# A change to a kernel

A Trainium2 kernel in raw Bass. Each change is traced through the code before it is run; then its result is given, and at the end why.

## The inputs

From the reference program:

~~~python
kernel_name = 'mk_decoder_postln_d1_seqx_r8_bb0b5a'
~~~

The reference program's inputs, by name, type and shape:

~~~text
x: float32 [16, 128, 128]
ctx_1024: float32 [16, 128, 128]
L0_attn_Wq: float32 [128, 128]
L0_attn_bq: float32 [128]
L0_attn_Wk: float32 [128, 128]
L0_attn_bk: float32 [128]
L0_attn_Wv: float32 [128, 128]
L0_attn_bv: float32 [128]
L0_attn_Wo: float32 [128, 128]
L0_attn_bo: float32 [128]
L0_attn_Weq: float32 [128, 128]
L0_attn_beq: float32 [128]
L0_attn_Wek: float32 [128, 128]
L0_attn_bek: float32 [128]
L0_attn_amp_w: float32 [16, 128]
L0_attn_amp_b: float32 [16]
L0_attn_ph_w: float32 [16, 128]
L0_attn_ph_b: float32 [16]
L0_attn_mix_w: float32 [16, 8, 8]
L0_attn_mix_b: float32 [16, 8]
L0_attn_ln_g: float32 [128]
L0_attn_ln_b: float32 [128]
L0_xattn_Wq: float32 [128, 128]
L0_xattn_bq: float32 [128]
L0_xattn_Wk: float32 [128, 128]
L0_xattn_bk: float32 [128]
L0_xattn_Wv: float32 [128, 128]
L0_xattn_bv: float32 [128]
L0_xattn_Wo: float32 [128, 128]
L0_xattn_bo: float32 [128]
L0_ffn_gate_w: float32 [16, 128]
L0_ffn_w1: float32 [16, 128, 64]
L0_ffn_w3: float32 [16, 128, 64]
L0_ffn_w2: float32 [16, 64, 128]
~~~

## The kernel

This version passes the check below. Parts that the changes do not touch are left out, as marked.

~~~python
import math
from contextlib import ExitStack
import concourse.bass as bass
from concourse import mybir
F32 = mybir.dt.float32
BF16 = mybir.dt.bfloat16
U8 = mybir.dt.uint8
ACT = mybir.ActivationFunctionType
ALU = mybir.AluOpType
AX = mybir.AxisListType
NB = 16
S = 128
D = 128
# ... lines 14 to 19 left out
SCALE = 1.0 / math.sqrt(HD)
# ... lines 21 to 24 left out
NG = H // GH
# ... lines 26 to 34 left out
class Batch:
    def __init__(self, pair, par):
        self.pair, self.par = pair, par
        self.n = pair * 2 + par
    def back(self, lag):
        p = self.par - lag
        return Batch(self.pair + p // 2, p % 2)
    @property
    def live(self):
        return not isinstance(self.n, int) or 0 <= self.n < NB
class Batch2(Batch):
# ... lines 46 to 48 left out
    def back(self, lag):
        k = self.buf - lag
        return Batch2(self.quad + k // 4, k % 4)
def slot_batch(n):
    return Batch2(n // 4, n % 4)
# ... lines 54 to 56 left out
def build(nc, a, k, out):
    with ExitStack() as ctx:
        def sb(name, shape, dt=F32):
            return ctx.enter_context(nc.sbuf_tensor(name, shape, dt))
        def sem(name):
            return ctx.enter_context(nc.semaphore(name))
# ... lines 63 to 87 left out
        ln_g = sb("ln_g", [128, D])
# ... lines 89 to 96 left out
        xl_all = sb("xl_all", [128, NB, D])
# ... lines 98 to 101 left out
        minus_half = sb("minus_half", [128, NB])
        eps_col = sb("eps_col", [128, 1])
# ... lines 104 to 121 left out
        shift = sb("shift", [128, 2, GH], BF16)
        top = sb("top", [128, 2, H], BF16)
        top_t = sb("top_t", [128, 2, S], BF16)
        prob = [sb(f"prob{p}", [128, GH, S]) for p in range(2)]
        prob_t = [sb(f"prob_t{p}", [128, GH, S]) for p in range(2)]
        prob2 = prob + prob_t
        pvs = sb("pvs", [128, NG, S])
        rden = sb("rden", [128, H])
# ... lines 130 to 136 stand in the diff
        rstd = sb("rstd", [128, 2])
        rt = vsz[:].rearrange("p b n -> p (b n)")[:, 0:8 * NB * NE].rearrange("p (a b e) -> p a b e", a=8, b=NB)
        r8 = sb("r8", [128, NB, 8])
        rsm = sb("rsm", [128, 4, NB])
        s3 = sb("s3", [128, NB, 3, NE], BF16)
        st = sb("st", [128, NB * S], BF16)
        scratch = stk[0][:].rearrange("p a h u t -> p (a h u t)").bitcast(F32)
        sg = [scratch[:, TC * p:TC * p + TC] for p in range(2)]
# ... lines 145 to 152 left out
        x1 = x_tok
# ... lines 154 to 173 left out
        class Layer:
            def __init__(self, n, kinds, spills):
# ... lines 176 to 200 left out
                self.o_tok = sem(f"o_tok{n}")
                self.normed = sem(f"normed{n}")
                self.norm_step = sem(f"norm_step{n}")
                self.o_t = sem(f"o_t{n}")
                self.o_t_ev = sem(f"o_t_ev{n}")
                self.o_out = sem(f"o_out{n}")
                self.tail = sem(f"tail{n}")
                self.var_eps = sem(f"var_eps{n}")
# ... lines 209 to 215 stand in the diff
        v2_mm = sem("v2_mm")
        v2_ready = sem("v2_ready")
        xb2 = sem("xb2")
        turn2 = sem("turn2")
        turn2_ev = sem("turn2_ev")
        sel_ready = sem("sel_ready")
        route_mm = sem("route_mm")
        route = sem("route")
# ... lines 224 to 246 left out
        def _(sp):
# ... lines 248 to 269 left out
            def spill(L, b):
                sp.wait_ge(L.low, b.n + 1)
                if L is L1:
                    sp.dma_start(scr1[bass.ds(b.n, 1)].rearrange("b a c p u t -> p (b a c) u t"),
                                 parts[b.par][:].rearrange("p a c u t -> p (a c) u t")).then_inc(L.spilled[b.par], 16)
                else:
                    sp.dma_start(scr2[bass.ds(b.n, 1)].rearrange("b a c p t -> p (b a c) t"),
                                 parts[b.par][:, :, :, 0, :].rearrange("p a c t -> p (a c) t")
                                 ).then_inc(L.spilled[b.par], 16)
            def stack(L, b):
# ... lines 280 to 290 left out
                if L is L1:
                    src = scr1[bass.ds(b.n, 1)].rearrange("b a c (f h) u t -> a (b c) f (h u t)", h=H)
                    dst = stk[b.par][:].rearrange("p a h u t -> p a (h u t)")
                else:
                    src = scr2[bass.ds(b.n, 1)].rearrange("b a c (f h) t -> a (b c) f (h t)", h=H)
# ... lines 296 to 305 left out
            def pair1(p):
                for par in range(2):
                    b = Batch(p, par)
                    if b.back(-1).live:
                        spill(L1, b.back(-1))
                    if isinstance(p, int) and p == 0:
                        sp.wait_ge(zeroed[par], 1)
                    stack(L1, b)
            spill(L1, Batch(0, 0))
            pair1(0)
            load_ffn()
            with sp.Fori(1, NB // 2 - 1) as p:
                pair1(p)
            pair1(NB // 2 - 1)
# ... lines 320 to 327 left out
            with sp.Fori(1, 3) as q:
                quad2(q)
            quad2(3)
            with sp.Fori(0, NCH) as c:
                sp.wait_ge(ftail, c * FT + FT)
                sp.dma_start(out[bass.ds(c * 4, 4)].rearrange("b t d -> t b d"), fout[:]).then_inc(stored, 16)
            sp.wait_ge(stored, 16 * NCH)
        @block.gpsimd
        def _(pool):
# ... lines 337 to 343 left out
            rows(row_in[:, D:2 * D], a["L0_attn_mix_b"].rearrange("h o -> (h o)"))
            rows(row_in[:, 2 * D:2 * D + H], a["L0_attn_amp_b"])
            rows(row_in[:, 2 * D + H:VSZ], a["L0_attn_ph_b"])
            rows(bo1[:], a["L0_attn_bo"])
            rows(ln_g[:], a["L0_attn_ln_g"])
            rows(ln_b[:], a["L0_attn_ln_b"])
            rows(bv2[:], a["L0_xattn_bv"])
            rows(bo2[:], a["L0_xattn_bo"])
# ... lines 352 to 357 stand in the diff
                pool.wait_ge(L.high, b.n + 1)
                if not isinstance(b.n, int) or b.n >= 1:
                    pool.wait_ge(L.low, b.n)
                pool.tensor_tensor(rest[:, :, L.kinds, :], pf[:, :, L.kinds, :], parts[b.par][:, :, 0, L.kinds, :],
                                   ALU.subtract).then_inc(L.rest, 1)
            def lowest(L, b):
                pool.wait_ge(L.mid, b.n + 1)
                with nc.allow_low_precision(reason="the third of three parts"):
                    pool.tensor_tensor(parts[b.par][:, :, 2, L.kinds, :], rest[:, :, L.kinds, :],
                                       parts[b.par][:, :, 1, L.kinds, :], ALU.subtract).then_inc(L.low, 1)
            def mix_values(b):
# ... lines 369 to 372 left out
                row = vsz[:, bass.ds(b.n, 1), :].rearrange("p b n -> p (b n)")
                val = row[:, 0:D]
                sup = row[:, D:2 * D].rearrange("p (h f) -> p h f", f=HD)
                c1 = coef[:, 0, bass.ds(b.n, 1), :].rearrange("p b h -> p (b h)").unsqueeze(2)
                c2 = coef[:, 1, bass.ds(b.n, 1), :].rearrange("p b h -> p (b h)").unsqueeze(2)
                ma = mixa[:].rearrange("p (h f) -> p h f", f=HD)
                mb = mixb[:].rearrange("p (h f) -> p h f", f=HD)
                pool.tensor_tensor(ma, sup, c1.broadcast_to([128, H, HD]), ALU.mult).then_inc(L1.v_step, 1)
                pool.tensor_tensor(mb[:, :, 1:HD], sup[:, :, 0:HD - 1], c2.broadcast_to([128, H, HD - 1]),
                                   ALU.mult).then_inc(L1.v_step, 1)
                pool.tensor_tensor(mb[:, :, 0:1], sup[:, :, HD - 1:HD], c2, ALU.mult).then_inc(L1.v_step, 1)
                pool.wait_ge(L1.v_step, b.n * 4 + 3)
                pool.tensor_tensor(mixc[:], mixa[:], mixb[:], ALU.add).then_inc(L1.v_step, 1)
# ... lines 386 to 399 stand in the diff
                                   ALU.pow).then_inc(L.rstd, 1)
# ... lines 401 to 413 stand in the diff
                for par in range(2):
                    slot1(p, par)
            for par in range(2):
                remainder(L1, Batch(0, par))
                lowest(L1, Batch(0, par))
            remainder(L1, Batch(1, 0))
            slot1(0, 0)
            pool.wait_ge(in_rows, 9 * 16)
            pool.wait_ge(in_x0, 16)
            pool.wait_ge(in_x, 3 * 16)
            pool.tensor_tensor(xb_all[:], x_tok[:], bo1[:].unsqueeze(1).broadcast_to([128, NB, D]),
                               ALU.add).then_inc(pool_set, 1)
            pool.tensor_tensor(xl_all[:], x_tok[:], ln_b[:].unsqueeze(1).broadcast_to([128, NB, D]),
# ... lines 427 to 433 stand in the diff
                pool.wait_ge(x1_out, hi)
                pool.tensor_tensor(xb_all[:, lo:hi, :], x1[:, lo:hi, :],
                                   bo2[:].unsqueeze(1).broadcast_to([128, hi - lo, D]), ALU.add).then_inc(xb2, 1)
            def values2(b):
                if isinstance(b.n, int) and b.n < 2:
                    pool.wait_ge(L1.pv, NG * NB)
                    pool.wait_ge(v2_ready, 4)
                else:
                    pool.wait_ge(L2.pv, NG * b.n - NG)
                pool.tensor_copy(vmix[b.par][:, :, 0, :],
                                 v2_all[:, bass.ds(b.n, 1), :].rearrange("p b (h f) -> p (b h) f", f=HD)
                                 ).then_inc(L2.v_ready, 1)
            def slot2(b):
                if b.back(5).live:
                    power(L2, b.back(5), 0, 4, 1, TAIL2)
                if b.back(-3).live:
                    remainder(L2, b.back(-3))
                if b.back(1).live:
                    values2(b.back(1))
                if b.back(-3).live:
                    lowest(L2, b.back(-3))
# ... lines 455 to 457 left out
            slot1(7, 0)
            pool.wait_ge(L1.low, NB)
            first_parts2(0)
            slot1(7, 1)
            residual_bias(0, 8)
            first_parts2(1)
            slot1(8, 0)
            first_parts2(2)
            slot1(8, 1)
            slot2(slot_batch(0))
            slot1(9, 0)
            slot2(slot_batch(1))
# ... lines 470 to 477 stand in the diff
                    slot2(Batch2(q, 0).back(-i4))
            for n in range(13, NB + 5):
                slot2(slot_batch(n))
            with pool.Fori(0, NCH) as c:
                pool.wait_ge(ftail, c * FT + 6)
                pool.tensor_tensor(frstd[:], fveps[:], minus_half[:, 0:4], ALU.pow).then_inc(frs, 1)
        @block.tensor
        def _(pe):
            def project(L, b, decayed):
# ... lines 487 to 492 left out
                xt = x_t[:, bass.ds(b.n * S, S)]
# ... lines 494 to 499 left out
                else:
                    pe.matmul(bank[6][:, 0:128], xw_t[:, 0, :], xt, start=True, stop=True)
                    m = pe.matmul(bank[6][:, 128:256], xw_t[:, 1, :], c_t[:, bass.ds(b.n * S, S)],
# ... lines 503 to 587 left out
            def to_tokens(L, b, steps, read):
                pe.wait_ge(L.pv_ev, b.n + 1)
                if not isinstance(b.n, int) or b.n >= 1:
                    pe.wait_ge(L.tail, b.n * steps - steps + read)
                elif L is L2:
                    pe.wait_ge(L1.tail, (NB - 1) * TAIL1 + 1)
# ... lines 594 to 602 left out
            def unit1(bb, g):
                if g == 2 and bb.back(-3).live:
                    project(L1, bb.back(-3), True)
                b = bb.back(1)
                if b.live:
                    score(b, g)
                for lag, stage in ((1, subtract_max), (2, turn)):
                    ub, ug = unit_back(b, g, lag)
                    if ub.live:
                        stage(ub, ug)
                ub, ug = unit_back(b, g, 3)
                if ub.live:
                    weigh(L1, ub, ug)
                if g == 3 and bb.back(2).live:
                    to_tokens(L1, bb.back(2), TAIL1, 1)
                if g == 1 and bb.back(3).live:
                    turn_out(L1, bb.back(3))
                if g == 2 and bb.back(3).live:
                    out_product(L1, bb.back(3), wo_t[:])
            def slot1(p, par):
                for g in range(NG):
                    unit1(Batch(p, par), g)
            def pair1(p):
                for par in range(2):
                    slot1(p, par)
            def unit2(bb, g):
                if g == 0 and bb.back(-3).live:
                    project(L2, bb.back(-3), False)
                sb_, sg_ = unit_back(bb.back(1), g, -2)
                if sb_.live:
                    score2(sb_, sg_)
                tb = bb.back(2)
                if tb.live:
                    score_t(tb, g)
                wb, wg = unit_back(tb, g, 2)
                if wb.live:
                    weigh(L2, wb, wg)
                if g == 1 and bb.back(4).live:
                    turn_out(L2, bb.back(4))
                if g == 2 and bb.back(4).live:
                    out_product(L2, bb.back(4), xw_t[:, 3, :])
                if g == 2 and bb.back(1).live:
                    turn_top(bb.back(1))
                if g == 3 and bb.back(3).live:
                    to_tokens(L2, bb.back(3), TAIL2, 1)
            def slot2(bb):
                for g in range(NG):
                    unit2(bb, g)
# ... lines 651 to 666 left out
            project(L1, Batch(0, 0), True)
# ... lines 668 to 675 left out
            project(L1, Batch(0, 1), True)
# ... lines 677 to 684 left out
            project(L1, Batch(1, 0), True)
            pe.wait_ge(dve_set, DV_WALL)
            pe.wait_ge(act_set, 4)
            for b in range(NB):
# ... lines 689 to 692 left out
                if b == 7:
                    project(L1, Batch(1, 1), True)
# ... lines 695 to 712 left out
            def begin2(n, g):
# ... lines 714 to 717 left out
                if (n, g) == (13, 2):
                    pe.wait_ge(v2_ready, 1)
                    pe.wait_ge(x1_out, 4)
                    turn_chunk(x1, 0, 6, turn1)
# ... lines 722 to 729 left out
            def turn_x1(c):
                pe.wait_ge(x1_out, 4 * c + 4)
                if c >= 2:
                    pe.wait_ge(turn1_ev, c)
                turn_chunk(x1, c, 1, turn1)
# ... lines 735 to 745 left out
            def route_first(n):
                if n == 12:
                    pe.wait_ge(turn1_ev, 4)
                    pe.wait_ge(L2.tail, 4 * TAIL2)
                    turn_chunk(x2, 0, 1, turn2)
                if n == 13:
                    pe.wait_ge(turn2_ev, 1)
                    pe.wait_ge(L2.tail, 8 * TAIL2)
# ... lines 754 to 759 left out
            slot1(0, 1)
            pair1(1)
            with pe.Fori(2, 6) as p:
                pair1(p)
            slot1(6, 0)
            for n in range(13, NB + 1):
                for g in range(NG):
                    unit1(Batch(n // 2, n % 2), g)
                    begin2(n, g)
            for n in range(NB + 1, NB + 3):
                for g in range(NG):
                    unit1(Batch(n // 2, n % 2), g)
# ... lines 772 to 775 left out
                    unit2(slot_batch(n - NB - 1), g)
# ... lines 777 to 782 left out
            slot2(slot_batch(2))
            slot2(slot_batch(3))
            turn_x1(3)
            with pe.Fori(1, 3) as q:
                for i4 in range(4):
                    slot2(Batch2(q, i4))
            for n in range(12, NB + 3):
                slot2(slot_batch(n))
# ... lines 791 to 796 left out
            def up(c, kk):
                u = c * KC + kk
                late = not isinstance(u, int) or u >= 2
                xt = x_t[:, bass.ds(c * TC, TC)]
# ... lines 801 to 809 left out
                pe.matmul(bank[4 + kk % 2][:], sel[:, kk, :], st[:, bass.ds(c * TC, TC)], start=True, stop=True
# ... lines 811 to 830 left out
            def route_second(c, kk):
                if (c, kk) == (0, 0):
                    slot2(slot_batch(NB + 3))
                if (c, kk) == (0, 2):
                    pe.wait_ge(L2.tail, NB * TAIL2)
# ... lines 836 to 847 left out
            with pe.Fori(2, NCH) as c:
# ... lines 849 to 851 left out
        def _(act):
# ... lines 853 to 857 left out
            def take_projection(L, b, decayed):
# ... lines 859 to 863 left out
                act.activation(pf[:, 0, 0, :], bank[6][:, 0:128], ACT.Identity, bias=bias_q[:, layer:layer + 1],
                               scale=SCALE).then_inc(L.proj_ev, 1)
                col = 2 if decayed else 5
                act.activation(pf[:, 1, 0, :], bank[6][:, at:at + 128], ACT.Identity,
                               bias=bias_t[:, col:col + 1]).then_inc(L.proj_ev, 1)
# ... lines 869 to 911 left out
                    act.wait_ge(L.o_tok, b.n)
                elif L is L2:
                    act.wait_ge(L1.o_tok, NB)
                act.copy(pvs[:].rearrange("p g t -> p (g t)"), bank[4 + b.par][:]).then_inc(L.pv_ev, 1)
            def take_out(L, b):
                act.wait_ge(L.o_t, b.n + 1)
                if not isinstance(b.n, int) or b.n >= 1:
                    act.wait_ge(L.o_out, b.n)
# ... lines 920 to 925 stand in the diff
                b = bb.back(1)
                for lag, stage in ((1, exponent), (2, take_turned)):
                    ub, ug = unit_back(b, g, lag)
                    if ub.live:
                        stage(L1, ub, ug)
                if g == 3 and bb.back(-3).live:
                    high(L1, bb.back(-3), True)
                if g == 2 and bb.back(2).live:
                    take_pv(L1, bb.back(2))
                if g == 0 and bb.back(-2).live:
# ... lines 936 to 941 stand in the diff
            def pair1(p):
                for par in range(2):
                    slot1(p, par)
            def unit2(bb, g):
                if g == 3 and bb.back(1).live:
                    take_top(bb.back(1))
                if bb.back(2).live:
                    exponent2(bb.back(2), g)
                if g == 0 and bb.back(-3).live:
                    take_projection(L2, bb.back(-3), False)
                if isinstance(bb.n, int) and (bb.n, g) == (15, 0):
                    route_exponent(0, NB // 2, 2)
                if g == 1 and bb.back(-3).live:
                    high(L2, bb.back(-3), False)
                if g == 1 and bb.back(4).live:
                    take_out(L2, bb.back(4))
                if g == 2 and bb.back(3).live:
                    take_pv(L2, bb.back(3))
                if g == 3 and bb.back(-3).live:
                    middle(L2, bb.back(-3))
            def slot2(bb):
                for g in range(NG):
                    unit2(bb, g)
# ... lines 965 to 972 left out
            for par in range(2):
                take_projection(L1, Batch(0, par), True)
                high(L1, Batch(0, par), True)
                take_x(1 + par)
                middle(L1, Batch(0, par))
            take_x(3)
            take_projection(L1, Batch(1, 0), True)
            high(L1, Batch(1, 0), True)
            slot1(0, 0)
            act.wait_ge(dve_set, DV_WALL + NB)
            act.activation(ph_t[:, 0], vsz[:, :, 2 * D:2 * D + H], ACT.Tanh, scale=0.5).then_inc(gate_step, 1)
            act.activation(ph_t[:, 1], vsz[:, :, 2 * D + H:VSZ], ACT.Tanh).then_inc(gate_step, 1)
            act.wait_ge(gate_step, 2)
            act.activation(ph_t[:, 3], ph_t[:, 1], ACT.Abs, scale=math.pi / 2).then_inc(gate_step, 1)
            act.activation(ph_t[:, 2], ph_t[:, 1], ACT.Sin, scale=math.pi / 2).then_inc(gate_step, 1)
            act.wait_ge(gate_step, 4)
            act.activation(ph_t[:, 4], ph_t[:, 3], ACT.Sin, scale=-1.0, bias=half_pi[:, 0:1]).then_inc(gate_step, 1)
# ... lines 990 to 1014 left out
            def route_exponent(lo, hi, steps):
                act.wait_ge(route, steps)
                act.activation(rt[:, 1, lo:hi, :], rt[:, 0, lo:hi, :], ACT.Exp).then_inc(route_exp, 1)
            def route_first(n):
                if n in (12, 13):
                    take_chunk(n - 12, 1, turn2, turn2_ev)
                if n == 17:
# ... lines 1022 to 1028 stand in the diff
                for g in range(NG):
                    unit1(Batch(n // 2, n % 2), g)
                    begin2(n, g)
            for n in range(NB + 1, NB + 3):
                for g in range(NG):
# ... lines 1034 to 1041 stand in the diff
                    slot2(Batch2(q, i4))
            for n in range(12, NB + 3):
                slot2(slot_batch(n))
                route_first(n)
            def gate(c, kk):
                u = c * KC + kk
                act.wait_ge(gate_mm, u + 1)
                if not isinstance(u, int) or u >= 2:
                    act.wait_ge(glu, u - 1)
                act.activation(sg[kk % 2], bank[kk % 2][:], ACT.Silu).then_inc(silu, 1)
            for kk in range(KC):
                gate(0, kk)
                if kk == 0:
                    slot2(slot_batch(NB + 3))
# ... lines 1056 to 1062 left out
            with act.Fori(2, NCH) as c:
# ... lines 1064 to 1066 left out
        def _(dve):
            made = [0]
            def step(ins):
# ... lines 1070 to 1076 left out
            def entangled(b):
# ... lines 1078 to 1081 left out
                dve.tensor_scalar(pf[:, 0, 1, :], bank[6][:, 128:256], bias_t[:, 1:2], SCALE * ENT, ALU.add, ALU.mult
                                  ).then_inc(L1.ent_ev, 1)
                dve.tensor_scalar(pf[:, 1, 1, :], bank[6][:, 384:512], bias_t[:, 3:4], None, ALU.add
                                  ).then_inc(L1.ent_ev, 1)
            dve.memset(stk[0][:].rearrange("p a h u t -> p (a h u t)").bitcast(F32), 0.0).then_inc(zeroed[0], 1)
            step(dve.memset(half_pi[:], math.pi / 2))
            dve.memset(top_t[:].rearrange("p a t -> p (a t)").bitcast(F32), 0.0).then_inc(zeroed[2], 1)
            dve.wait_ge(in_bias, 7 * 16)
            n = step(dve.tensor_copy(bias_perm[:].rearrange("r (f h) -> r f h", h=H),
# ... lines 1091 to 1093 left out
            for i in range(4):
                n = step(dve.tensor_copy(wqk1[:, i // 2, i % 2, :, :],
# ... lines 1096 to 1098 left out
            step(dve.tensor_copy(bias_t[:, 0:6], bank[3][:, 128:134]))
            n = step(dve.tensor_copy(bias_t[:, 6:7], bank[3][:, 141:142]))
            after(n)
            step(dve.tensor_scalar(bias_q[:, 0:1], bias_t[:, 0:1], SCALE, None, ALU.mult))
            n = step(dve.tensor_scalar(bias_q[:, 1:2], bias_t[:, 4:5], SCALE, None, ALU.mult))
            assert n == DV_COLS
            dve.wait_ge(in_small, 5 * 16)
            n = step(dve.tensor_tensor(mix_bd_n[:], mix_n[:].unsqueeze(1).broadcast_to([128, H, HD]),
                                       head_mask[:].unsqueeze(2).broadcast_to([128, H, HD]), ALU.mult))
            assert n == DV_MIX
            step(dve.memset(st[:], 0.0))
            n = step(dve.memset(bv_cols[:], 1.0))
            after(n)
            step(dve.tensor_scalar(bv_cols[:], bv_cols[:], bias_t[:, 6:7], None, ALU.mult))
            entangled(Batch(0, 0))
            dve.wait_ge(in_const, 16)
            step(dve.tensor_scalar(neg_ident[:], ident[:], -1.0, None, ALU.mult))
            step(dve.tensor_copy(ident_bf[:], ident[:]))
            dve.wait_ge(pe_set, PE_W - 1)
            step(dve.tensor_copy(wall[:, 0:D], bank[1][:, 0:128]))
            step(dve.tensor_copy(wo_t[:], bank[1][:, 128:256]))
            for i in range(2):
                step(dve.tensor_copy(xw_t[:, i, :].rearrange("p (f h) -> p f h", h=H),
                                     bank[1][:, 256 + 128 * i:384 + 128 * i].rearrange("p (h f) -> p f h", f=HD)))
            dve.wait_ge(pe_set, PE_W)
            step(dve.tensor_copy(xw_t[:, 2:4, :].rearrange("p a n -> p (a n)"), bank[2][:, 0:256]))
            step(dve.tensor_copy(wall[:, 2 * D:VSZ], bank[2][:, 256:288]))
            step(dve.tensor_copy(gate_t[:], bank[2][:, 288:304]))
            dve.wait_ge(pe_set, PE_MIX)
            n = step(dve.tensor_copy(mix_bd[:], bank[3][:, 0:128]))
            assert n == DV_SUP
            entangled(Batch(0, 1))
            dve.wait_ge(in_rows, 9 * 16)
            step(dve.tensor_copy(row_bias[:, 0:D], row_in[:, 0:D]))
            step(dve.tensor_copy(row_bias[:, 2 * D:VSZ], row_in[:, 2 * D:VSZ]))
            dve.wait_ge(pe_set, PE_SUP)
            step(dve.tensor_copy(wall[:, D:2 * D], bank[0][:, 0:128]))
            n = step(dve.tensor_tensor(row_bias[:, D:2 * D], bank[0][:, 128:256], row_in[:, D:2 * D], ALU.add))
            assert n == DV_WALL
            entangled(Batch(1, 0))
            after(n)
            for b in range(NB):
                dve.wait_ge(pe_set, PE_VSZ + b + 1)
                n = step(dve.tensor_tensor(vsz[:, b, :], bank[b % 4][:, 0:VSZ], row_bias[:], ALU.add))
                if b == 8:
                    entangled(Batch(1, 1))
            dve.wait_ge(act_set, 8)
            for p in range(2):
                n = step(dve.memset(bank[4 + p][:], 0.0))
            assert n == DV_END
            def mixing_factors():
                dve.wait_ge(gate_step, 5)
                dve.tensor_scalar(ph_t[:, 5], ph_t[:, 0], SUP / 2, SUP / 2, ALU.mult, ALU.add).then_inc(gate_step, 1)
                dve.tensor_tensor(ph_t[:, 3], ph_t[:, 2], ph_t[:, 2], ALU.mult).then_inc(gate_step, 1)
                dve.wait_ge(gate_step, 7)
                dve.tensor_tensor(ph_t[:, 4], ph_t[:, 2], ph_t[:, 4], ALU.mult).then_inc(gate_step, 1)
                dve.tensor_scalar(ph_t[:, 3], ph_t[:, 3], -2.0, 1.0, ALU.mult, ALU.add).then_inc(gate_step, 1)
                dve.wait_ge(gate_step, 9)
                dve.tensor_tensor(ph_t[:, 1], ph_t[:, 4], ph_t[:, 5], ALU.mult).then_inc(gate_step, 1)
                dve.tensor_tensor(coef[:, 0], ph_t[:, 3], ph_t[:, 5], ALU.mult).then_inc(gate_step, 1)
                dve.wait_ge(gate_step, 11)
                dve.tensor_scalar(coef[:, 1], ph_t[:, 1], 2.0, None, ALU.mult).then_inc(gate_step, 1)
            def pick(L, b, g):
# ... lines 1162 to 1166 left out
                dve.tensor_tensor(decayed_e[:, g % 2], bank[2][:].rearrange("p (h t) -> p h t", h=GH),
                                  decay[:].unsqueeze(1).broadcast_to([128, GH, S]), ALU.mult).then_inc(L.picked, 1)
            def maximum(b, g):
# ... lines 1170 to 1174 left out
                with nc.allow_low_precision(reason="the shift cancels"):
                    for j in range(GH):
                        m = dve.tensor_tensor_reduce(
                            out=bank[g % 2][:, 128 * j:128 * j + 128], in0=bank[g % 2][:, 128 * j:128 * j + 128],
                            in1=decayed_e[:, g % 2, j, :], scale=1.0, scalar=-3.0e38, op0=ALU.add, op1=ALU.max,
# ... lines 1180 to 1189 left out
            def divide(L, b):
# ... lines 1191 to 1198 left out
                dve.tensor_tensor(attn_o[:].rearrange("p (h f) -> p h f", f=HD), o[:, :, 0:HD],
                                  rden[:].unsqueeze(2).broadcast_to([128, H, HD]), ALU.mult).then_inc(L.normed, 1)
            def moments(L, b, which, src, steps, first):
                dve.wait_ge(L.tail, b.n * steps + first)
                dve.bn_stats(stats[:, which, :], src).then_inc(L.tail, 1)
                dve.wait_ge(L.tail, b.n * steps + first + 1)
                carry()
                dve.bn_aggr(mv[:, which, :], stats[:, which, :]).then_inc(L.tail, 1)
                dve.wait_ge(L.tail, b.n * steps + first + 2)
                dve.tensor_scalar(veps[:, which:which + 1], mv[:, which, 1:2], EPS, None, ALU.add
                                  ).then_inc(L.tail, 1)
            def residual(L, b, steps):
                dve.wait_ge(L.o_out, b.n + 1)
                if not isinstance(b.n, int) or b.n >= 1:
                    dve.wait_ge(L.tail, b.n * steps)
                dve.tensor_tensor(res[:], bank[7][:, 128:256],
                                  xb_all[:, bass.ds(b.n, 1), :].rearrange("p b n -> p (b n)"),
                                  ALU.add).then_inc(L.tail, 1)
            def norm_out(L, b, which, src, dst, steps, need):
                dve.wait_ge(L.rstd, need)
# ... lines 1219 to 1253 stand in the diff
                dve.reciprocal(rden[:], o[:, :, HD:HD + 1].rearrange("p h r -> p (h r)")).then_inc(L1.norm_step, 1)
            def normalise(b):
                o = bank[7][:].rearrange("p (h r) -> p h r", r=32)
                dve.wait_ge(L1.norm_step, b.n + 1)
                if not isinstance(b.n, int) or b.n >= 1:
                    dve.wait_ge(L1.o_t, b.n)
                dve.tensor_tensor(attn_o[:].rearrange("p (h f) -> p h f", f=HD), o[:, :, 0:HD],
# ... lines 1261 to 1295 stand in the diff
            def pair1(p):
                for par in range(2):
                    slot1(p, par)
            def unit2(bb, g):
                n = bb.n if isinstance(bb.n, int) else None
                if g == 3 and bb.back(4).live:
                    residual(L2, bb.back(4), TAIL2)
                sb_, sg_ = unit_back(bb.back(1), g, -2)
                if sb_.live:
                    maximum2(sb_, sg_)
                if g == 0 and bb.back(4).live:
                    divide(L2, bb.back(4))
                if g == 1 and bb.back(5).live:
                    c = bb.back(5)
                    norm_out(L2, c, 0, res[:], x2, TAIL2, c.n + 1)
                if g == 3 and bb.back(4).live:
                    moments(L2, bb.back(4), 0, res[:], TAIL2, 1)
                if n in (15, 16):
                    route_stage(NG * (n - 15) + g, 0, NB // 2, 1)
            def slot2(bb):
                for g in range(NG):
                    unit2(bb, g)
            def values(c):
                dve.wait_ge(v2_mm, c + 1)
                dve.tensor_tensor(v2_all[:, 4 * c:4 * c + 4, :],
                                  bank[6][:].rearrange("p (b n) -> p b n", b=4),
                                  bv2[:].unsqueeze(1).broadcast_to([128, 4, D]), ALU.add).then_inc(v2_ready, 1)
            dve.wait_ge(in_feat, 16)
# ... lines 1324 to 1330 stand in the diff
                for g in range(NG):
                    unit1(n // 2, n % 2, g)
                    if (n, g) == (13, 0):
# ... lines 1334 to 1340 stand in the diff
            done = [0]
            def rstep(ins):
                done[0] += 1
                ins.then_inc(route, 1)
                dve.wait_ge(route, done[0])
            def route_stage(n, lo, hi, at):
                def by_expert(t):
                    return t.unsqueeze(2).broadcast_to([128, hi - lo, NE])
                r = [rt[:, i, lo:hi, :] for i in range(8)]
                q = [rsm[:, i, lo:hi] for i in range(4)]
                if n == 0:
# ... lines 1352 to 1354 left out
                    rstep(dve.tensor_tensor(r[0], lg, by_expert(q[0]), ALU.subtract))
# ... lines 1356 to 1363 left out
                elif n == 2:
                    rstep(dve.tensor_reduce(q[1], r[2], AX.X, ALU.add))
                    rstep(dve.tensor_scalar(q[2], q[1], -1.0, float(TOPK), ALU.mult, ALU.add))
# ... lines 1367 to 1373 left out
                elif n == 5:
                    rstep(dve.tensor_tensor(r[6], r[6], r[3], ALU.mult))
                    rstep(dve.tensor_tensor(r[6], r[6], r[2], ALU.add))
                    rstep(dve.tensor_tensor(r[6], r[6], r[1], ALU.mult))
                elif n == 6:
                    rstep(dve.tensor_reduce(q[3], r[6], AX.X, ALU.add))
                    rstep(dve.reciprocal(q[3], q[3]))
                    rstep(dve.tensor_tensor(r[7], r[6], by_expert(q[3]), ALU.mult))
                else:
                    rstep(dve.tensor_copy(s3[:, lo:hi, 0, :], r[7]))
                    rstep(dve.tensor_tensor(r[0], r[7], s3[:, lo:hi, 0, :], ALU.subtract))
                    rstep(dve.tensor_copy(s3[:, lo:hi, 1, :], r[0]))
                    rstep(dve.tensor_tensor(r[1], r[0], s3[:, lo:hi, 1, :], ALU.subtract))
                    rstep(dve.tensor_copy(s3[:, lo:hi, 2, :], r[1]))
# ... lines 1388 to 1398 stand in the diff
            for n in range(13, NB + 3):
                slot2(slot_batch(n))
            divide(L2, slot_batch(NB - 1))
            norm_out(L2, slot_batch(NB - 2), 0, res[:], x2, TAIL2, NB - 1)
            assert done[0] == RT_S3, done[0]
            ROUTE_AT = [(0, 5), (0, 6), (0, 7), (1, 0), (1, 2), (1, 4), (1, 5), (1, 6)]
            def glu_step(c, kk):
                u = c * KC + kk
                dve.wait_ge(up_mm, u + 1)
                dve.wait_ge(silu, u + 1)
                dve.tensor_tensor(h1[kk % 2], bank[2 + kk % 2][:], sg[kk % 2], ALU.mult).then_inc(glu, 1)
# ... lines 1410 to 1412 left out
                dve.tensor_tensor(actt[kk % 2], bank[4 + kk % 2][:], h1[kk % 2], ALU.mult).then_inc(glu_s, 1)
            def finish(c, part):
                at = c * FT
                if part == 0:
                    dve.wait_ge(down, c * KC + KC)
                    dve.tensor_tensor(fres[:], bank[6][:].rearrange("p (b n) -> p b n", b=4),
                                      x2[:, bass.ds(c * 4, 4), :], ALU.add).then_inc(ftail, 1)
                    dve.wait_ge(ftail, at + 1)
                    for t in range(4):
                        dve.bn_stats(fstats[:, t, :], fres[:, t, :]).then_inc(fst, 1)
                    dve.wait_ge(fst, c * 4 + 4)
                    carry()
                    for t in range(4):
                        dve.bn_aggr(fmv[:, t, :], fstats[:, t, :]).then_inc(ftail, 1)
                    dve.wait_ge(ftail, at + 5)
                    dve.tensor_scalar(fveps[:], fmv[:, :, 1], EPS, None, ALU.add).then_inc(ftail, 1)
                else:
# ... lines 1430 to 1432 left out
                    for t in range(4):
                        dve.tensor_scalar(fout[:, t, :], fres[:, t, :], fmv[:, t, 0:1], frstd[:, t:t + 1],
                                          ALU.subtract, ALU.mult).then_inc(ftail, 1)
            def chunk(c):
                for kk in range(KC):
                    glu_step(c, kk)
                    if isinstance(c, int) and (c, kk) == (0, 0):
                        b = slot_batch(NB - 1)
                        residual(L2, b, TAIL2)
                        moments(L2, b, 0, res[:], TAIL2, 1)
                    if isinstance(c, int) and (c, kk) == (0, 1):
                        norm_out(L2, slot_batch(NB - 1), 0, res[:], x2, TAIL2, NB)
# ... lines 1445 to 1450 left out
            with dve.Fori(2, NCH) as c:
# ... lines 1452 to 1489 left out
~~~

## The check

Each version is built for the chip and then run in the instruction-level simulator with its race detector on. The run must end, and the outputs must be finite and agree with the reference within bounds. A version can fail by a data race, a semaphore race, a deadlock, NaN or inf, wrong values, a read of memory that it has not written, or a refusal by the build. The simulator fills memory that was never written with NaN and refuses most reads of bytes that still belong to an earlier tile. The race detector takes semaphore waits and drains, with what follows from them, as order. Queue order serves between TensorE's matmuls and transposes, except in the row-tile case below; on another engine it does not order a compute instruction's write after an earlier compute instruction's read, whatever the distance. It also counts as data races, when nothing orders them, two engines on one PSUM bank and 32-partition quadrant, reads included; two matmuls from different row tiles of one tiling mode into one bank and quadrant; and two Pool instructions in which different Q7 cores both read or both write the same 16 partitions, the cores being counted from each operand's start partition. A wait on an engine's compute instruction covers its earlier compute instructions. Most reads of SBUF or PSUM bytes last written under another tensor's name are refused, padding included.

## Change 1, to the kernel above

~~~diff
--- before.py
+++ after.py
@@ -130,7 +130,12 @@
         attn_o = sb("attn_o", [128, D])
         attn_ot = sb("attn_ot", [128, D])
         res = sb("res", [128, D])
-        res2 = sb("res2", [128, D])
+        res2 = [sb(f"res2{p}", [128, D]) for p in range(2)]
+        centred = sb("centred", [128, D])
+        gained = sb("gained", [128, D])
+        neg_mean = sb("neg_mean", [128, 2])
+        neg_bias = sb("neg_bias", [128, 2])
+        zero_col = sb("zero_col", [128, 1])
         stats = sb("stats", [128, 2, 6])
         mv = sb("mv", [128, 2, 2])
         veps = sb("veps", [128, 2])
@@ -209,7 +214,14 @@
                 self.rstd = sem(f"rstd{n}")
         L1, L2 = Layer(1, slice(0, 2), 1), Layer(2, slice(0, 1), 1)
         zeroed = [sem("zeroed0"), sem("zeroed1"), sem("zeroed2")]
-        TAIL1, TAIL2 = 7, 5
+        TAIL1, TAIL2 = 3, 5
+        root = [sem("root0"), sem("root1")]
+        root_step = [sem("root_step0"), sem("root_step1")]
+        centre = sem("centre")
+        gain = sem("gain")
+        summed = sem("summed")
+        sum_stats = sem("sum_stats")
+        sum_mv = sem("sum_mv")
         turn1 = sem("turn1")
         turn1_ev = sem("turn1_ev")
         x1_out = sem("x1_out")
@@ -352,6 +364,7 @@
             pool.memset(stk[1][:].rearrange("p a h u t -> p (a h u t)").bitcast(F32), 0.0).then_inc(zeroed[1], 1)
             pool.memset(minus_half[:], -0.5)
             pool.memset(eps_col[:], EPS)
+            pool.memset(zero_col[:], 0.0)
             for p in range(2):
                 pool.memset(vmix[p][:, :, 1, :], 1.0)
             def remainder(L, b):
@@ -386,14 +399,30 @@
                 pool.wait_ge(L1.v_step, b.n * 4 + 4)
                 pool.tensor_tensor(vmix[b.par][:, :, 0, :], mixc[:].rearrange("p (h f) -> p h f", f=HD),
                                    val.rearrange("p (h f) -> p h f", f=HD), ALU.add).then_inc(L1.v_ready, 1)
-            def inverse_root(b, which, step):
-                pool.wait_ge(L1.tail, b.n * TAIL1 + step)
-                if not isinstance(b.n, int) or which == 1 or b.n >= 1:
-                    pool.wait_ge(L1.rstd, b.n * 2 + which)
-                pool.tensor_tensor(veps[:, 0:1], mv[:, which, 1:2], eps_col[:, 0:1], ALU.add).then_inc(L1.var_eps, 1)
-                pool.wait_ge(L1.var_eps, b.n * 2 + which + 1)
-                pool.tensor_tensor(rstd[:, which:which + 1], veps[:, 0:1], minus_half[:, 0:1],
-                                   ALU.pow).then_inc(L1.rstd, 1)
+            def inverse_root(b, which):
+                if which == 0:
+                    pool.wait_ge(L1.tail, b.n * TAIL1 + 3)
+                else:
+                    pool.wait_ge(sum_mv, b.n + 1)
+                if not isinstance(b.n, int) or b.n >= 1:
+                    pool.wait_ge(centre if which == 0 else x1_out, b.n)
+                c = slice(which, which + 1)
+                pool.tensor_tensor(veps[:, c], mv[:, which, 1:2], eps_col[:, 0:1], ALU.add
+                                   ).then_inc(root_step[which], 1)
+                pool.tensor_tensor(neg_mean[:, c], zero_col[:, 0:1], mv[:, which, 0:1], ALU.subtract
+                                   ).then_inc(root_step[which], 1)
+                pool.wait_ge(root_step[which], b.n * 3 + 2)
+                pool.tensor_tensor(rstd[:, c], veps[:, c], minus_half[:, 0:1], ALU.pow).then_inc(root_step[which], 1)
+                pool.wait_ge(root_step[which], b.n * 3 + 3)
+                pool.tensor_tensor(neg_bias[:, c], neg_mean[:, c], rstd[:, c], ALU.mult).then_inc(root[which], 1)
+            def gain_and_sum(b):
+                pool.wait_ge(centre, b.n + 1)
+                pool.tensor_tensor(gained[:], centred[:], ln_g[:], ALU.mult).then_inc(gain, 1)
+                pool.wait_ge(gain, b.n + 1)
+                if not isinstance(b.n, int) or b.n >= 2:
+                    pool.wait_ge(x1_out, b.n - 1)
+                pool.tensor_tensor(res2[b.par][:], gained[:], xl_all[:, bass.ds(b.n, 1), :].rearrange("p b n -> p (b n)"),
+                                   ALU.add).then_inc(summed, 1)
             def power(L, b, which, step, per, steps):
                 pool.wait_ge(L.tail, b.n * steps + step)
                 pool.tensor_tensor(rstd[:, which:which + 1], veps[:, which:which + 1], minus_half[:, 0:1],
@@ -401,13 +430,15 @@
             def slot1(p, par):
                 b = Batch(p, par)
                 if b.back(4).live:
-                    inverse_root(b.back(4), 0, 3)
+                    inverse_root(b.back(4), 0)
                 if b.back(-2).live:
                     lowest(L1, b.back(-2))
                 if b.back(1).live:
                     mix_values(b.back(1))
                 if b.back(4).live:
-                    inverse_root(b.back(4), 1, 7)
+                    gain_and_sum(b.back(4))
+                if b.back(5).live:
+                    inverse_root(b.back(5), 1)
                 if b.back(-3).live:
                     remainder(L1, b.back(-3))
             def pair1(p):
@@ -427,7 +458,8 @@
                                ALU.add).then_inc(pool_set, 1)
             slot1(0, 1)
             pair1(1)
-            with pool.Fori(2, 6) as p:
+            pair1(2)
+            with pool.Fori(3, 6) as p:
                 pair1(p)
             pair1(6)
             def residual_bias(lo, hi):
@@ -470,8 +502,9 @@
             residual_bias(8, 12)
             slot1(9, 1)
             slot2(slot_batch(2))
+            slot1(10, 0)
+            slot2(slot_batch(3))
             residual_bias(12, NB)
-            slot2(slot_batch(3))
             slot2(slot_batch(4))
             with pool.Fori(1, 3) as q:
                 for i4 in range(1, 5):
@@ -920,6 +953,16 @@
                 elif L is L2:
                     act.wait_ge(L1.o_out, NB)
                 act.copy(attn_ot[:], bank[7][:, 0:128]).then_inc(L.o_t_ev, 1)
+            def centre_rows(b):
+                act.wait_ge(root[0], b.n + 1)
+                if not isinstance(b.n, int) or b.n >= 1:
+                    act.wait_ge(summed, b.n)
+                act.activation(centred[:], res[:], ACT.Identity, bias=neg_bias[:, 0:1], scale=rstd[:, 0:1]
+                               ).then_inc(centre, 1)
+            def norm_x1(b):
+                act.wait_ge(root[1], b.n + 1)
+                act.activation(x1[:, bass.ds(b.n, 1), :].rearrange("p b n -> p (b n)"), res2[b.par][:], ACT.Identity,
+                               bias=neg_bias[:, 1:2], scale=rstd[:, 1:2]).then_inc(x1_out, 1)
             def unit1(bb, g):
                 if g == 2 and bb.back(-3).live:
                     take_projection(L1, bb.back(-3), True)
@@ -936,6 +979,10 @@
                     middle(L1, bb.back(-2))
                 if g == 1 and bb.back(3).live:
                     take_out(L1, bb.back(3))
+                if g == 2 and bb.back(4).live:
+                    centre_rows(bb.back(4))
+                if g == 1 and bb.back(6).live:
+                    norm_x1(bb.back(6))
             def slot1(p, par):
                 for g in range(NG):
                     unit1(Batch(p, par), g)
@@ -1022,7 +1069,8 @@
                     take_shares(0, 1)
             slot1(0, 1)
             pair1(1)
-            with act.Fori(2, 6) as p:
+            pair1(2)
+            with act.Fori(3, 6) as p:
                 pair1(p)
             slot1(6, 0)
             for n in range(13, NB + 1):
@@ -1034,8 +1082,11 @@
                     unit1(Batch(n // 2, n % 2), g)
                     unit2(slot_batch(n - NB - 1), g)
                 take_chunk(n - NB, 1, turn1, turn1_ev)
-            slot2(slot_batch(2))
-            slot2(slot_batch(3))
+            for n in range(NB + 3, NB + 5):
+                for g in range(NG):
+                    unit1(Batch(n // 2, n % 2), g)
+                    unit2(slot_batch(n - NB - 1), g)
+            norm_x1(Batch(NB // 2 - 1, 1))
             take_chunk(3, 1, turn1, turn1_ev)
             with act.Fori(1, 3) as q:
                 for i4 in range(4):
@@ -1219,35 +1270,28 @@
                 dve.tensor_scalar(dst[:, bass.ds(b.n, 1), :].rearrange("p b n -> p (b n)"), src,
                                   mv[:, which, 0:1], rstd[:, which:which + 1],
                                   ALU.subtract, ALU.mult).then_inc(L.tail, 1)
-            def mean_var(b, which, step):
-                dve.wait_ge(L1.tail, b.n * TAIL1 + step)
+            def mean_var(b, which):
+                if which == 0:
+                    dve.wait_ge(L1.tail, b.n * TAIL1 + 2)
+                else:
+                    dve.wait_ge(sum_stats, b.n + 1)
+                if not isinstance(b.n, int) or b.n >= 1:
+                    dve.wait_ge(root[which], b.n)
                 carry(2)
-                dve.bn_aggr(mv[:, which, :], stats[:, which, :]).then_inc(L1.tail, 1)
+                dve.bn_aggr(mv[:, which, :], stats[:, which, :]).then_inc(L1.tail if which == 0 else sum_mv, 1)
             def add_residual(b):
                 dve.wait_ge(L1.o_out, b.n + 1)
+                if not isinstance(b.n, int) or b.n >= 1:
+                    dve.wait_ge(centre, b.n)
                 dve.tensor_tensor(res[:], bank[7][:, 128:256],
                                   xb_all[:, bass.ds(b.n, 1), :].rearrange("p b n -> p (b n)"),
                                   ALU.add).then_inc(L1.tail, 1)
             def res_stats(b):
                 dve.wait_ge(L1.tail, b.n * TAIL1 + 1)
                 dve.bn_stats(stats[:, 0, :], res[:]).then_inc(L1.tail, 1)
-            def centre(b):
-                dve.wait_ge(L1.tail, b.n * TAIL1 + 3)
-                dve.scalar_tensor_tensor(res[:], res[:], mv[:, 0, 0:1], ln_g[:], ALU.subtract, ALU.mult
-                                         ).then_inc(L1.tail, 1)
-            def scale_add(b):
-                dve.wait_ge(L1.tail, b.n * TAIL1 + 4)
-                dve.wait_ge(L1.rstd, b.n * 2 + 1)
-                dve.scalar_tensor_tensor(res2[:], res[:], rstd[:, 0:1],
-                                         xl_all[:, bass.ds(b.n, 1), :].rearrange("p b n -> p (b n)"),
-                                         ALU.mult, ALU.add).then_inc(L1.tail, 1)
             def res2_stats(b):
-                dve.wait_ge(L1.tail, b.n * TAIL1 + 5)
-                dve.bn_stats(stats[:, 1, :], res2[:]).then_inc(L1.tail, 1)
-            def norm_x1(b):
-                dve.wait_ge(L1.rstd, b.n * 2 + 2)
-                dve.tensor_scalar(x1[:, bass.ds(b.n, 1), :].rearrange("p b n -> p (b n)"), res2[:],
-                                  mv[:, 1, 0:1], rstd[:, 1:2], ALU.subtract, ALU.mult).then_inc(x1_out, 1)
+                dve.wait_ge(summed, b.n + 1)
+                dve.bn_stats(stats[:, 1, :], res2[b.par][:]).then_inc(sum_stats, 1)
             def sums_reciprocal(b):
                 dve.wait_ge(L1.o_tok, b.n + 1)
                 o = bank[7][:].rearrange("p (h r) -> p h r", r=32)
@@ -1261,35 +1305,29 @@
                                   rden[:].unsqueeze(2).broadcast_to([128, H, HD]), ALU.mult).then_inc(L1.normed, 1)
             def unit1(p, par, g):
                 bb = Batch(p, par)
-                b, b3, b4, ahead = bb.back(1), bb.back(3), bb.back(4), bb.back(-3)
+                b, b3, b4, b5, ahead = bb.back(1), bb.back(3), bb.back(4), bb.back(5), bb.back(-3)
                 if b.live:
                     pick(L1, b, g)
                 if g == 0 and b4.live:
-                    mean_var(b4, 0, 2)
+                    mean_var(b4, 0)
                 if g == 0 and b3.live:
                     sums_reciprocal(b3)
-                if g == 2 and b4.live:
-                    res2_stats(b4)
+                if g == 1 and b5.live:
+                    res2_stats(b5)
                 if g == 3 and b3.live:
                     add_residual(b3)
                 if b.live:
                     maximum(b, g)
                 if isinstance(p, int) and (p, par, g) == (0, 1, 0):
                     mixing_factors()
-                if g == 0 and b4.live:
-                    centre(b4)
                 if g == 0 and b3.live:
                     normalise(b3)
-                if g == 1 and b4.live:
-                    scale_add(b4)
                 if g == 2 and ahead.live:
                     entangled(ahead)
-                if g == 2 and b4.live:
-                    mean_var(b4, 1, 6)
+                if g == 2 and b5.live:
+                    mean_var(b5, 1)
                 if g == 3 and b3.live:
                     res_stats(b3)
-                if g == 3 and b4.live:
-                    norm_x1(b4)
             def slot1(p, par):
                 for g in range(NG):
                     unit1(p, par, g)
@@ -1324,7 +1362,8 @@
             slot1(0, 1)
             dve.wait_ge(pool_set, 2)
             pair1(1)
-            with dve.Fori(2, 6) as p:
+            pair1(2)
+            with dve.Fori(3, 6) as p:
                 pair1(p)
             slot1(6, 0)
             for n in range(13, NB + 1):
@@ -1334,7 +1373,7 @@
                         values(0)
                     if n > 13 and g == 2:
                         values(n - 13)
-            for n in range(NB + 1, NB + 4):
+            for n in range(NB + 1, NB + 5):
                 for g in range(NG):
                     unit1(n // 2, n % 2, g)
                     unit2(slot_batch(n - NB - 1), g)
@@ -1388,11 +1427,11 @@
             def scan(r, src, sh, dst):
                 rstep(dve.tensor_copy(r[dst][:, :, 0:sh], r[src][:, :, 0:sh]))
                 rstep(dve.tensor_tensor(r[dst][:, :, sh:NE], r[src][:, :, sh:NE], r[src][:, :, 0:NE - sh], ALU.add))
-            slot2(slot_batch(3))
+            dve.wait_ge(xb2, 1)
+            slot2(slot_batch(4))
             dve.wait_ge(xb2, 3)
             dve.wait_ge(in_ffn, 4 * 16)
             dve.tensor_copy(sel[:], sel_f[:]).then_inc(sel_ready, 1)
-            slot2(slot_batch(4))
             with dve.Fori(1, 3) as q:
                 for i4 in range(1, 5):
                     slot2(Batch2(q, 0).back(-i4))
~~~

### Trace

**Step 1. Inventory.**
- Buffers: `res2` becomes a pair. `centred`, `gained`, `neg_mean`, `neg_bias` and `zero_col` are new.
- Semaphores: `TAIL1` goes 7 to 3. `root[2]`, `root_step[2]`, `centre`, `gain`, `summed`, `sum_stats` and `sum_mv` are added.
- Pool: memset of `zero_col`; new `inverse_root` and `gain_and_sum`; `slot1` runs `inverse_root(.,1)` at lag 5; pair 2 is peeled; `slot1(10, 0)` is added; `residual_bias(12, NB)` moves after `slot2(3)`.
- ScalarE: `centre_rows` at (lag 4, g 2), `norm_x1` at (lag 6, g 1), peel of pair 2, units 19 and 20, a final `norm_x1(15)`.
- VectorE: `centre`, `scale_add` and `norm_x1` removed; second statistics at lag 5; loop to n=20; `slot2(4)` moved behind `xb2 >= 1`.

**Step 2. TAIL1 count.** The increments per batch are `add_residual`, `res_stats` and `mean_var(.,0)`, three in all. For b=5 they give 16, 17, 18. `mean_var` waits 17, Pool waits 18. `to_tokens(b)` waits 3(b-1)+1, the bank 7 read of `add_residual(b-1)`. The L2 wait is 46, which is `add_residual(15)`. The counts agree.

**Step 3. Pool scalars.** `root_step` gains 3 per batch: waits b*3+2 and b*3+3 match two and three increments. Can `veps`, `neg_mean` or `rstd` of b be overwritten while b-1 still uses them? `pool.wait_ge(centre if which == 0 else x1_out, b.n)` needs ScalarE's b-1 instruction, which waited `root` >= b, the increment on the last Pool multiply. The readers on both engines are covered. `mv` is rewritten only after `root[which] >= b`. Columns 0 and 1 are separate, and the old shared `veps[:, 0:1]` is gone.

**Step 4. `centred`, `gained`, `res2`.** `centre_rows(b)` waits `summed >= b`, so both Pool instructions of b-1 are finished; `gain_and_sum(b)` waits `centre >= b+1` and inherits that, so `gained` is free. The read of `gained` waits `gain >= b+1`. `res2[par]` at b waits `x1_out >= b-1`, meaning `norm_x1(b-2)`, which follows `res2_stats(b-2)` through `sum_mv` and `root[1]`. For b=0 and 1 no wait is needed. The loop from p=3 starts at n=6, b=2, where b-1=1 is right.

**Step 5. `res`.** `add_residual(b)` waits `centre >= b`, so ScalarE has read b-1. L2 `residual(0)` has no `centre` wait. Does it overwrite `res` under `centre_rows(15)`? ScalarE issues `centre_rows(15)` at n=19 and `take_out(L2, 0)` in `slot2(4)`, later. The residual waits `L2.o_out >= 1`, whose product needs that evacuation, and a wait on it covers earlier ScalarE work. The same chain protects `stats`, `mv`, `veps` and `rstd` column 0.

**Step 6. `stats[:, 1]`.** `res2_stats(b)` at (b+5, 1) overwrites what `mean_var(b-1, 1)` read at (b+4, 2). Its `summed >= b+1` is issued on Pool before `inverse_root(b-1, 1)`, so that wait does not cover it. In the steady state `mean_var(b+1, 0)` at (b+5, 0) waits for `res_stats(b+1)`, issued at (b+4, 3) after the read; that closes it for b up to 14. At n=20, `mean_var(16, 0)` is not live. Between (19, 2) and (20, 1) VectorE runs `maximum2` in unit2(2,2), (2,3) and (3,0). If `score2` reuses a bank after two units, the wait in unit2(3,0) follows `maximum2` of unit2(2,2), issued after `mean_var(14, 1)`. The bodies of `score2` and `maximum2` are left out, so this place stays open, and no printed line shows a fault.

**Step 7. Other VectorE waits lost.** `rden` at b waits `o_tok >= b+1`, which waited for `add_residual(b-1)`, issued after `normalise(b-1)`. `stats[:, 0]` at b waits tail 3b+1, past the aggregate 3b. Both hold without `rstd` waits.

**Step 8. Deadlock, steady slot n=10.** Pool `inverse_root(6,0)` needs VectorE (10,0). ScalarE (10,1) `norm_x1(4)` needs Pool slot 9. ScalarE (10,2) `centre_rows(6)` needs `root[0]` 7 and `summed` 6. Pool `gain_and_sum(6)` needs `centre` 7 and `x1_out` 5, which (10,1) gives. VectorE (10,1) `res2_stats(5)` needs Pool slot 9, and (10,2) gives `sum_mv` 6. Pool `inverse_root(5,1)` needs that and `x1_out` 5. VectorE (10,3) needs `centre` 7, from (10,2). No edge goes backwards.

**Step 9. Start.** At n=4 batch 0 is centred; at n=5 its second statistics run; at n=6 `norm_x1(0)` runs. The conditional waits are skipped at b=0. Peeled pair 2 keeps n=4 and n=5 static.

**Step 10. End.** At n=19 Pool sums 15. At n=20 VectorE gives `sum_mv` 16, ScalarE (20,1) gives `x1_out` 15, and Pool gives `root[1]` 16. ScalarE then issues `norm_x1(15)`, giving 16. Pool `slot2(3)` runs before `residual_bias(12, NB)`; its `values2(2)` waits `L2.pv >= 4`, reached in PE `slot2(3)`, not needing `x1_out` 16. PE `turn_x1(3)` follows its `slot2(3)`, and `take_chunk(3, ...)` follows `norm_x1(15)`. VectorE `slot2(4)` needs `xb2 >= 1`, covering rows 0 to 7, and reads only row 0; `xb2 >= 3` afterwards needs nothing from later VectorE work.

**Step 11. Interleaving at 13 to 16.** Pool `first_parts2(0)` sits before `slot1(7, 1)`, and ScalarE (15,2) now needs that slot's `root[0]`. The ScalarE `begin2` body is left out. VectorE (15,1) already needed the same Pool slot before the change, through `scale_add`, so the required point moves earlier on ScalarE by about one unit. A normal placement in n=14 stays ahead of it.

**Step 12. `x1` and Pool inputs.** `norm_x1` writes `x_tok` rows after `root[1]`, which follows Pool's reads of `x_tok`. `residual_bias` waits on `x1_out` for its rows; 8 arrives at n=13, 12 at n=17. `turn_chunk` at (13,2) needs 4, given at n=9, and its `v2_ready` wait covers VectorE. `ln_g` is behind `in_rows`; `xl_all` and `zero_col` are written by Pool and covered by later `v_step` waits.

**Step 13. Legality and values.** The new Pool operands are all SBUF. ACTIVATE takes `[128,1]` bias and scale pointers. `res*rstd - mean*rstd`, then gain and `xl_all`, equals the old formula up to rounding. About 1.5 KiB is added, and the total cannot be formed.

**Step 14. Weighing.** No printed line fails. The riskiest new access is `stats[:, 1]` at n=20, which rests on hidden `maximum2` waits; for earlier batches the `L1.tail` wait in `mean_var(b, 0)` closes it. Next is the tighter ScalarE order at 15. The forecast is a pass, with a data race as the main alternative.

Verdict before the run: it passes the check (chance of passing: 75 in 100).

### Result

The version passed the check. It also gave the right result on a Trainium2 chip.

## Why change 1 passed

A near version deadlocked:

~~~text
DeadlockException: Deadlock detected!
simulate(): machine quiescent with 20 timeline(s) still parked — deadlock:
  core 0 I-1846: parked on SemWait { wait: SyncWait { sync_type: semaphore, id: 135, ant_name: Some("exped1"), wait_mode: sem_ge_reg, wait_value: None, wait_reg: Some("PE_tmp_1797") }, receive_overhead_ns: 29 }
  core 0 I-4710: parked on SemWait { wait: SyncWait { sync_type: semaphore, id: 122, ant_name: Some("rest1"), wait_mode: sem_ge_reg, wait_value: None, wait_reg: Some("Activation_tmp_4707") }, receive_overhead_ns: 8 }
[cut]
~~~

From that version to this one:

~~~diff
--- before.py
+++ after.py
@@ -131,5 +131,5 @@
         attn_ot = sb("attn_ot", [128, D])
         res = sb("res", [128, D])
-        res2 = sb("res2", [128, D])
+        res2 = [sb(f"res2{p}", [128, D]) for p in range(2)]
         centred = sb("centred", [128, D])
         gained = sb("gained", [128, D])
@@ -420,7 +420,7 @@
                 pool.tensor_tensor(gained[:], centred[:], ln_g[:], ALU.mult).then_inc(gain, 1)
                 pool.wait_ge(gain, b.n + 1)
-                if not isinstance(b.n, int) or b.n >= 1:
-                    pool.wait_ge(x1_out, b.n)
-                pool.tensor_tensor(res2[:], gained[:], xl_all[:, bass.ds(b.n, 1), :].rearrange("p b n -> p (b n)"),
+                if not isinstance(b.n, int) or b.n >= 2:
+                    pool.wait_ge(x1_out, b.n - 1)
+                pool.tensor_tensor(res2[b.par][:], gained[:], xl_all[:, bass.ds(b.n, 1), :].rearrange("p b n -> p (b n)"),
                                    ALU.add).then_inc(summed, 1)
             def power(L, b, which, step, per, steps):
@@ -962,5 +962,5 @@
             def norm_x1(b):
                 act.wait_ge(root[1], b.n + 1)
-                act.activation(x1[:, bass.ds(b.n, 1), :].rearrange("p b n -> p (b n)"), res2[:], ACT.Identity,
+                act.activation(x1[:, bass.ds(b.n, 1), :].rearrange("p b n -> p (b n)"), res2[b.par][:], ACT.Identity,
                                bias=neg_bias[:, 1:2], scale=rstd[:, 1:2]).then_inc(x1_out, 1)
             def unit1(bb, g):
@@ -1292,5 +1292,5 @@
             def res2_stats(b):
                 dve.wait_ge(summed, b.n + 1)
-                dve.bn_stats(stats[:, 1, :], res2[:]).then_inc(sum_stats, 1)
+                dve.bn_stats(stats[:, 1, :], res2[b.par][:]).then_inc(sum_stats, 1)
             def sums_reciprocal(b):
                 dve.wait_ge(L1.o_tok, b.n + 1)
~~~

The danger is a circular wait inside Pool's `slot1`, where `gain_and_sum(bb.back(4))` is issued before `inverse_root(bb.back(5), 1)`.

With one `res2`, the near version waited `pool.wait_ge(x1_out, b.n)` before writing the sum. For b=1, in slot n=5, that needs `norm_x1(0)`. ScalarE runs `norm_x1(0)` only after `act.wait_ge(root[1], b.n + 1)`, and `root[1]` reaches 1 only in `inverse_root(0, 1)`, which is later in the same Pool slot. Pool is in order, so no schedule escapes.

The message fits. I-4710 is parked on `rest1`, which Pool's `remainder` raises at the end of a slot. PE's I-1846 on `exped1` is likely downstream. The printed part does not show Pool's own parked wait.

With two buffers the wait is `pool.wait_ge(x1_out, b.n - 1)`. It needs `norm_x1(b-2)`, whose `root[1]` value b-1 comes from Pool slot b+3. ScalarE issues it at (b+4, 1), before `centre_rows(b)` at (b+4, 2). The wait still protects `res2[b.par]`, whose last readers are `res2_stats(b-2)` and `norm_x1(b-2)`.

The deciding rule comes from the code: an in-order queue must not wait for something that needs its own later instruction.

The trace in hindsight. The forecast was right. Steps 4 and 8 decided it. Step 4 ties `res2[par]` at b to `norm_x1(b-2)`. Step 8 shows for n=10 that Pool's need of `x1_out` 5 is met by ScalarE (10,1), which depends only on Pool slot 9. Step 6's case at n=20 rested on the left-out `score2` and `maximum2` bodies, and step 11 on a left-out `begin2` and a guessed placement. The pass settles both for the simulator. The chip run gave the right result but does not by itself prove the ordering in step 6.

To carry over. When a pipeline stage moves to a later slot, check every buffer-reuse wait on an in-order engine. The awaited reader must not depend on an instruction that the same engine issues after the wait, and if it does at distance one, a second buffer with the wait relaxed by one can open the cycle.
